# A change to a kernel

A Trainium2 kernel in raw Bass. Each change is traced through the code before it is run; then its result is given, and at the end why.

## The inputs

The reference program's inputs, by name, type and shape:

~~~text
L0_attn_a_x: float32 [8, 256, 128]
L0_attn_a_Wq: float32 [128, 128]
L0_attn_a_bq: float32 [128]
L0_attn_a_Wk: float32 [128, 128]
L0_attn_a_bk: float32 [128]
L0_attn_a_Wv: float32 [128, 128]
L0_attn_a_bv: float32 [128]
L0_attn_a_Wo: float32 [128, 128]
L0_attn_a_bo: float32 [128]
L0_attn_b_Wq: float32 [128, 128]
L0_attn_b_Wk: float32 [128, 128]
L0_attn_b_Wv: float32 [128, 128]
L0_attn_b_Wo: float32 [128, 128]
L0_ffn_ln1_w: float32 [128]
L0_ffn_ln1_b: float32 [128]
L0_ffn_ln2_w: float32 [128]
L0_ffn_ln2_b: float32 [128]
L0_ffn_w_qkv: float32 [128, 384]
L0_ffn_b_qkv: float32 [384]
L0_ffn_w_o: float32 [128, 128]
L0_ffn_b_o: float32 [128]
L0_ffn_w_gate: float32 [128, 8]
L0_ffn_w1: float32 [8, 128, 512]
L0_ffn_b1: float32 [8, 512]
L0_ffn_w2: float32 [8, 512, 128]
L0_ffn_b2: float32 [8, 128]
~~~

## The kernel

This version passes the check below. Parts that the changes do not touch are left out, as marked.

~~~python
import concourse.bass as bass
from concourse import mybir
from contextlib import ExitStack
F32 = mybir.dt.float32
F32R = mybir.dt.float32r
U32 = mybir.dt.uint32
ALU = mybir.AluOpType
ACT = mybir.ActivationFunctionType
AX = mybir.AxisListType
P = 128
D = 128
NB = 8
T = 256
TT = T // P
NT = NB * TT
H = 16
HD = D // H
SL = 32
HG = P // SL
NG = H // HG
NP = H // 2
SHIFT = 27
E = 8
FF = 512
FC = FF // P
BLK = 512
NBLK = NB * T // BLK
BT = BLK // P
EPS = 1e-5
SCALE = float(HD) ** -0.5
LAYERS = ["rope", "ffn", "cov", "ffn"]
EXP_SCALE = {"rope": SCALE, "ffn": SCALE, "cov": 1.0 / HD}
KB = 3
ROUND = float(1 << 23)
VB = 4
NFOLD = 1
HB = NB // 2
# ... lines 38 to 43 stand in the diff
XG = 4
GROUP = [(half * NTL + i, min(XG, NTL - i)) for half in range(2) for i in range(0, NTL, XG)]
NGRP = len(GROUP)
GROUP_OF = {first: q for q, (first, _) in enumerate(GROUP)}
class Event:
    def __init__(self, sem, per):
        self.sem = sem
        self.per = per if isinstance(per, dict) else {k: per for k in LAYERS}
    def after(self, layer, b, k=None):
        per = self.per.get(LAYERS[layer], 0)
        return sum(NB * self.per.get(LAYERS[l], 0) for l in range(layer)) + b * per + (per if k is None else k)
class BlockEvent:
    def __init__(self, sem, per, n=NBLK):
        self.sem = sem
        self.per = per
        self.n = n
    def after(self, ph, j, k=None):
        return (ph * self.n + j) * self.per + (self.per if k is None else k)
def need(eng, event, layer, b, k=None):
    v = event.after(layer, b, k)
    if v > 0:
        eng.wait_ge(event.sem, v)
class Bank:
    def __init__(self):
        self.free = None
    def take(self, eng):
        if self.free is not None:
            need(eng, *self.free)
    def give(self, event, layer, b, k=None):
        self.free = (event, layer, b, k)
class Ring:
    def __init__(self, n):
# ... lines 76 to 87 stand in the diff
    ctx = ExitStack()
    with ctx:
        def sb(name, shape, dt=F32):
            return ctx.enter_context(nc.sbuf_tensor(name, shape, dt))
        def sb2(name, shape):
            at = -(-nc.sbuf_base // 32) * 32
            rounded = sb(name, shape, F32R)
            return rounded, nc.alloc_sbuf_tensor_at(name + "_32", shape, F32, offset=at)
        def sem(name):
            return ctx.enter_context(nc.semaphore(name))
        def event(name, per):
            return Event(sem(name), per)
        X = sb("X", [P, NB, TT, D])
        Hs = sb("Hs", [P, NB, TT, D])
        w_o = {k: sb(f"w_o_{k}", [P, D]) for k in ("rope", "ffn", "cov")}
        b_qkv = {k: sb(f"b_qkv_{k}", [P, 3, D]) for k in ("rope", "ffn")}
        b_o = {k: sb(f"b_o_{k}", [P, D]) for k in ("rope", "ffn")}
# ... lines 105 to 129 left out
        R1 = sb("R1", [P, 3, TT, H, HD])
# ... lines 131 to 134 left out
        KQ = sb("KQ", [P, 2, KB, NG, T], F32R)
# ... lines 136 to 139 left out
        Pr = sb("Pr", [P, 2, HG, TT, T])
# ... lines 141 to 154 left out
        Yb = sb("Yb", [P, NY, D])
        Yg = sb("Yg", [P, NYG, D])
        OH = sb("OH", [P, NT, 2, E])
        SH = sb("SH", [P, NT, 2])
        sortc = sb("sortc", [P, 3 * P + E + E * E + NTL])
# ... lines 160 to 162 left out
        tile_no = sortc[:, 3 * P + E + E * E:3 * P + E + E * E + NTL]
# ... lines 164 to 168 left out
        rank = sb("rank", [P, GROUPS, E])
        place = sb("place", [P, GROUPS])
        SLOT = sb("SLOT", [P, 2, GROUPS], U32)
        past = sb("past", [P, NTL, E])
        npast = sb("npast", [P, NTL])
# ... lines 174 to 179 stand in the diff
        gap = sb("gap", [P, BT])
        second = sb("second", [P, BT])
        denom = sb("denom", [P, BT])
        pick = sb("pick", [P, BT, E])
        WE = sb("WE", [P, NT, E])
        WT = sb("WT", [E, 2, BT, P])
        bankE = ctx.enter_context(nc.psum_tensor("bankE", [P, HG, TT, T], F32))
        bankR = ctx.enter_context(nc.psum_tensor("bankR", [P, 3, 512], F32))
        bankO = ctx.enter_context(nc.psum_tensor("bankO", [P, 512], F32))
# ... lines 189 to 202 left out
        y_out = [sem(f"y_out{k}") for k in range(NY)]
        y_in = [sem(f"y_in{k}") for k in range(NYG)]
# ... lines 205 to 225 left out
        raw = event("raw", H)
# ... lines 227 to 230 left out
        scores = event("scores", H)
        exped = event("exped", H)
        pv = event("pv", NG)
        pv_copied = event("pv_copied", 2)
# ... lines 235 to 240 left out
        wo = event("wo", 1)
        res = event("res", 1)
        ln3_stats = event("ln3_stats", {"ffn": 4})
        u_ready = event("u_ready", {"ffn": 7})
        uT = event("uT", ffn_only)
# ... lines 246 to 251 stand in the diff
        gate_exp = BlockEvent(sem("gate_exp"), 1)
        ranked = BlockEvent(sem("ranked"), 2, 2)
        sorted_ = BlockEvent(sem("sorted"), 13, 2)
        x_turned = BlockEvent(sem("x_turned"), 1, NGRP)
        x_copied = BlockEvent(sem("x_copied"), 1, NGRP)
        hid = BlockEvent(sem("hid"), 1, NAT)
        hid_act = BlockEvent(sem("hid_act"), FC, NAT)
        expert = BlockEvent(sem("expert"), 1, NAT)
        evacuated = BlockEvent(sem("evacuated"), 1, NAT)
        mixed = BlockEvent(sem("mixed"), 2 * TT, NB)
        weT = BlockEvent(sem("weT"), 1)
        weT_copied = BlockEvent(sem("weT_copied"), 1)
        b2mix = BlockEvent(sem("b2mix"), 1)
# ... lines 265 to 270 stand in the diff
            return bankE[:, ring_e.place[key]].rearrange("p k q -> p (k q)")
        def dve_bank(*key):
            return bankR[:, ring_r.place[key]]
        def sequences(ph, s):
            return [(2 * ph + x // NB, x % NB) if 0 <= x < 2 * NB else None for x in range(s - 5, s + 1)]
        STEPS = 2 * NB + 5
# ... lines 277 to 285 left out
        def group_at(at):
            return GROUP_OF.get(at + XG + 2) if at % NTL + XG + 2 < NTL else None
# ... lines 288 to 294 left out
        ring_e, ring_r = Ring(HG), Ring(3)
        block = ctx.enter_context(nc.Block())
        @block.sync
        def _(sp):
            xin = d["x"].rearrange("b (t p) d -> p b t d", p=P)
            for b in range(NB):
                sp.dma_start(X[:, b], xin[:, b]).then_inc(in_x[b], 16)
            sp.dma_start(w_gate[:], d["w_gate"]).then_inc(in_ffn, 16)
            sp.dma_start(w_qkv["ffn"][:], d["w_qkv_ffn"]).then_inc(in_ffn, 16)
            sp.dma_start(w_o["ffn"][:], d["w_o_ffn"]).then_inc(in_ffn, 16)
            sp.dma_start(b_qkv["ffn"][:], d["b_qkv_ffn"]).then_inc(in_ffn, 16)
            sp.dma_start(b_o["ffn"][:], d["b_o_ffn"]).then_inc(in_ffn, 16)
            sp.dma_start(lncols[:], d["lncols"]).then_inc(in_ffn, 16)
            sp.dma_start(w_qkv["cov"][:], d["w_qkv_cov"]).then_inc(in_cov, 16)
            sp.dma_start(w_o["cov"][:], d["w_o_cov"]).then_inc(in_cov, 16)
            sp.dma_start(w2[:], d["w2"].rearrange("e (c p) d -> p (e c) d", p=P)).then_inc(in_moe, 16)
            sp.dma_start(b2[:], d["b2"]).then_inc(in_moe, 16)
            sp.dma_start(iota[:], d["iota"]).then_inc(in_moe, 16)
            sp.dma_start(sortc[:], d["sortc"]).then_inc(in_moe, 16)
            sp.wait_ge(zero_set, 1)
            for half in range(2):
                sp.dma_start(sorted_u[half].rearrange("(i p) d -> p i d", p=P),
                             Yg[:, 0:1, :].broadcast_to([P, NTL, D])).then_inc(zeroed, 16)
            def set_shift(layer, b, half):
                need(sp, mT_copied, layer, b, half + 1)
                for g in range(2):
                    sp.dma_start(QT[SHIFT:P:SL, kq(layer, b), 2 * half + g, :].bitcast(U32),
                                 MT[HG * g:HG * g + HG, b % 2, half, :].bitcast(U32)).then_inc(shifted[half].sem, 16)
            def load_x(ph, q):
                half, i = divmod(GROUP[q][0], NTL)
                n, k = GROUP[q][1], (ph * NGRP + q) % NXG
                if i == 0:
                    sp.wait_ge(scattered[half], 16 * GROUPS * (ph + 1))
# ... lines 328 to 330 left out
            def load_w(ph, at):
                half, i = divmod(at, NTL)
                k = (ph * NAT + at) % NW
                if i == 0:
                    need(sp, sorted_, ph, half)
                e = sp.value_load(EID[0:1, half, i:i + 1], min_val=0, max_val=E - 1)
                need(sp, hid_act, ph, at - NW)
                sp.dma_start(W1[:, k], d["w1b"][bass.ds(e, 1)].rearrange("o p f -> (o p) f")).then_inc(w1_in[k], 16)
            for ph in range(2):
# ... lines 340 to 343 left out
                    if m:
                        set_shift(*m, 0)
                for at in range(NW):
                    load_w(ph, at)
                for q in range(2 * NXG):
                    load_x(ph, q)
# ... lines 350 to 355 stand in the diff
                        for q in range(NGRP // 2, NGRP // 2 + 2 * NXG):
                            load_x(ph, q)
# ... lines 358 to 363 stand in the diff
        def _(pe):
            mm = nc.tensor.matmul
            turn = nc.tensor.transpose
            def head_rows(layer, b, h):
                return slice(SL * (h % HG), SL * (h % HG) + SL), kq(layer, b), h // HG
            def do_scores(layer, b, i):
                if i % 4 == 0:
                    need(pe, shifted[i // 4], layer, b)
                for h in (2 * i, 2 * i + 1):
                    ring_e.take(pe, ("S", layer, b, h))
                    rows, kb, g = head_rows(layer, b, h)
                    for z in range(TT):
                        k = mm(act_bank("S", layer, b, h)[:, z * T:z * T + T], KT[rows, kb, g, z * P:z * P + P],
                               QT[rows, kb, g, :], start=True, stop=True)
                    k.then_inc(scores.sem, 1)
                    ring_e.give(("S", layer, b, h), exped, layer, b, h + 1)
            def do_raw(layer, b, i):
                if i == 0:
                    need(pe, qT_copied, layer, b)
                for h in (2 * i, 2 * i + 1):
                    ring_r.take(pe, ("raw", layer, b, h))
                    rows, kb, g = head_rows(layer, b, h)
# ... lines 386 to 388 left out
                    k.then_inc(raw.sem, 1)
                    ring_r.give(("raw", layer, b, h), maxed, layer, b, h + 1)
            def do_pv(layer, b, g, kc):
# ... lines 392 to 402 left out
                if kc == TT - 1:
                    k.then_inc(pv.sem, 1)
# ... lines 405 to 423 left out
            def do_proj(layer, b):
# ... lines 425 to 430 left out
                for t in range(TT):
# ... lines 432 to 435 left out
                    mm(dst, ZT[:, 1, tok], w_hi[kind][:], start=False, stop=True).then_inc(proj.sem, 1)
# ... lines 437 to 496 left out
            def do_fold():
# ... lines 498 to 500 left out
                mm(dve_bank("fold")[:, 0:3 * D], lnb1[:], w_qkv["ffn"][:], start=True, stop=True).then_inc(fold, 1)
# ... lines 502 to 576 left out
            def do_rank(ph, half, part):
                own = OH[:, half * HB * TT:(half + 1) * HB * TT].rearrange("p n k e -> p (n k e)")
                if part == 0:
                    need(pe, gated, ph, 2 * half + 1)
                    ring_r.take(pe, ("totals", ph, half))
                    mm(dve_bank("totals", ph, half)[:, 0:P], own, ones, start=True, stop=True).then_inc(ranked.sem, 1)
                    ring_r.give(("totals", ph, half), sorted_, ph, half, 1)
                else:
                    need(pe, sorted_, ph, half, 1)
                    ring_r.take(pe, ("rank", ph, half))
                    bank = dve_bank("rank", ph, half)
                    mm(bank[:, P:P + E], totals[:], of_expert, start=True, stop=True)
                    mm(bank[:, 0:P], below, own, start=True, stop=False)
                    mm(bank[:, 0:P], totals[:], earlier_groups, start=False, stop=True).then_inc(ranked.sem, 1)
# ... lines 591 to 599 left out
            def hidden(ph, at):
# ... lines 601 to 605 left out
                ring_e.take(pe, ("hid", ph, at))
                for c in range(FC):
                    k = mm(act_bank("hid", ph, at)[:, c * P:c * P + P], W1[:, n % NW, c * P:c * P + P],
                           XTT[:, (ph * NGRP + q) % 2, j, :], start=True, stop=True)
                k.then_inc(hid.sem, 1)
                ring_e.give(("hid", ph, at), hid_act, ph, at)
            def outputs(ph, at):
                half, i = divmod(at, NTL)
                if i == 0:
                    need(pe, sorted_, ph, half)
                e = pe.value_load(EID[0:1, half, i:i + 1], min_val=0, max_val=E - 1)
                need(pe, hid_act, ph, at)
                ring_r.take(pe, ("out", ph, at))
                for c in range(FC):
                    k = mm(dve_bank("out", ph, at)[:, 0:D], G[:, (ph * NAT + at) % NGB, c, :],
                           w2[:, bass.ds(e * FC + c, 1), :].rearrange("p o d -> p (o d)"),
# ... lines 622 to 627 stand in the diff
                for t in range(BT):
                    k = turn(act_bank("weT", ph, j)[0:E, t * P:t * P + P], WE[:, j * BT + t, :], ident[:])
                k.then_inc(weT.sem, 1)
                ring_e.give(("weT", ph, j), weT_copied, ph, j)
            def do_b2(ph, j):
                need(pe, weT_copied, ph, j)
                ring_r.take(pe, ("b2", ph, j))
                for t in range(BT):
                    k = mm(dve_bank("b2", ph, j)[:, t * D:t * D + D], WT[:, j % 2, t, :], b2[:], start=True, stop=True)
                k.then_inc(b2mix.sem, 1)
                ring_r.give(("b2", ph, j), b2_added, ph, j)
# ... lines 639 to 668 left out
            def mixture(ph):
# ... lines 670 to 679 left out
                for half in range(2):
                    turn_x(ph, half * NGRP // 2)
                    turn_x(ph, half * NGRP // 2 + 1)
                    for at in range(half * NTL, half * NTL + LEAD):
                        hidden(ph, at)
                    for at in range(half * NTL, half * NTL + NTL):
                        if at % NTL + LEAD < NTL:
                            hidden(ph, at + LEAD)
                        outputs(ph, at)
# ... lines 689 to 694 stand in the diff
            pe.wait_ge(w_rope, 3)
            for ph in range(2):
                for s in own_steps(ph):
                    if ph == 0 and s == 8:
                        pe.wait_ge(in_moe, 4 * 16)
                    if ph == 0 and s == 3:
                        pe.wait_ge(in_rope2, 4 * 16)
# ... lines 702 to 707 stand in the diff
            act.dma_start(ident[:], d["ident"]).then_inc(in_rope, 16)
            act.dma_start(b_qkv["rope"][:], d["b_qkv_rope"]).then_inc(in_rope, 16)
            act.dma_start(ropeA[:], d["ropeA"]).then_inc(in_rope2, 16)
            act.dma_start(ropeB[:], d["ropeB"]).then_inc(in_rope2, 16)
            act.dma_start(w_o["rope"][:], d["w_o_rope"]).then_inc(in_rope2, 16)
# ... lines 713 to 715 left out
            def do_exp(layer, b, i):
                for h in (2 * i, 2 * i + 1):
                    need(act, scores, layer, b, h + 1)
                    need(act, pv, layer, b, h // HG - 1)
                    nc.scalar.activation(Pr[:, (h // HG) % 2, h % HG],
                                         act_bank("S", layer, b, h).rearrange("p (k q) -> p k q", k=TT), ACT.Exp,
                                         scale=EXP_SCALE[LAYERS[layer]]).then_inc(exped.sem, 1)
            def do_pv(layer, b, half):
                need(act, pv, layer, b, 2 * half + 2)
                if half == 0:
                    need(act, outT, layer, b, 0)
                copy(OT[:, half, :], bankO[:, half * T:half * T + T]).then_inc(pv_copied.sem, 1)
            def do_mT(layer, b, half):
# ... lines 729 to 732 left out
                copy(MT[:, b % 2, half, :], act_bank("mT", layer, b, half)[0:2 * HG, 0:T]).then_inc(mT_copied.sem, 1)
# ... lines 734 to 758 left out
            def do_onT(layer, b):
                need(act, onT, layer, b)
                need(act, wo, layer, b, 0)
                copy(OnT[:], act_bank("onT", layer, b)[:, 0:T]).then_inc(onT_copied.sem, 1)
# ... lines 763 to 814 left out
            def do_weT(ph, j):
# ... lines 816 to 818 left out
                copy(WT[:, j % 2], act_bank("weT", ph, j)[0:E, :].rearrange("e (t p) -> e t p", t=BT)).then_inc(
# ... lines 820 to 838 left out
            def store(ph, at):
                half, i = divmod(at, NTL)
                k = (ph * NAT + at) % NY
                if ph and i == 0:
                    need(act, mixed, ph - 1, HB * half + HB - 1)
                need(act, evacuated, ph, at)
                act.dma_start(sorted_y[half][i * P:i * P + P, :], Yb[:, k]).then_inc(y_out[k], 16)
# ... lines 846 to 864 left out
            def mixture(ph):
# ... lines 866 to 870 left out
                for half in range(2):
                    for x in range(2):
                        copy_x(ph, half * NGRP // 2 + x)
                        hidden(ph, half * NTL + x)
                    if half:
                        for at in range(NTL - LAG, NTL):
                            store(ph, at)
                    for at in range(half * NTL, half * NTL + NTL):
                        if at % NTL + 2 < NTL:
# ... lines 880 to 892 stand in the diff
                mixture(ph)
        @block.vector
        def _(dve):
            v = nc.vector
            tt = v.tensor_tensor
            vones = Vx[:].rearrange("p v t (r k j) s -> p (v t r) k j s", r=2, k=2)
            v.memset(Vx[:], 0.0).then_inc(ready_dve, 1)
            dve.wait_ge(in_rope, 3 * 16)
            v.tensor_copy(ident_r[:].rearrange("p (x q) -> p x q", x=2),
                          ident[:].unsqueeze(1).broadcast_to([P, 2, P])).then_inc(w_rope, 1)
            v.tensor_copy(w_hi["rope"][:], w_qkv["rope"][:]).then_inc(w_rope, 1)
            dve.wait_ge(w_rope, 2)
            tt(w_lo["rope"][:], w_qkv["rope"][:], as32(w_hi["rope"][:]), ALU.subtract).then_inc(w_rope, 1)
# ... lines 906 to 933 left out
            def do_proj(layer, b):
# ... lines 935 to 938 left out
                for t in range(TT):
# ... lines 940 to 943 left out
                    else:
                        tt(dst, src, b_qkv[kind][:], ALU.add).then_inc(proj_copied.sem, 1)
# ... lines 946 to 955 left out
            def rotate(layer, b, c, x):
# ... lines 957 to 959 left out
                own, table = ((R1, ropeA), (R2, ropeB))[x]
                tt(flat(own[:, c:c + 1]), rope_operands(heads(QKV[:, c:c + 1]))[x], flat(table[:, c:c + 1]),
                   ALU.mult).then_inc(roped.sem, 1)
            def turn(layer, b, part):
                if LAYERS[layer] == "cov":
                    qk, sq = heads(QKV[:, 0:2]), R1[:, 0:2].rearrange("p c t h x -> p (c t h) x")
                    if part == 0:
                        need(dve, proj_copied, layer, b)
                        v.scalar_tensor_tensor(sq, qk, 1.0 / (HD - 1), qk, ALU.mult, ALU.mult).then_inc(squared.sem, 1)
                    else:
                        need(dve, squared, layer, b, 1)
                        v.tensor_reduce(hsq[:], sq, AX.X, ALU.add).then_inc(squared.sem, 1)
            def do_max(layer, b, i):
                for h in (2 * i, 2 * i + 1):
                    need(dve, raw, layer, b, h + 1)
                    v.tensor_reduce(M[:, b % 2, :, h], dve_bank("raw", layer, b, h).rearrange("p (t k) -> p t k", t=TT),
                                    AX.X, ALU.max, negate=True).then_inc(maxed.sem, 1)
            def divide(layer, b):
# ... lines 978 to 985 left out
                for k in range(2):
                    at_k = k * (HD + 1)
                    tt(on[:, :, k], o[:, :, :, at_k:at_k + HD],
                       rd[:, :, k].unsqueeze(3).broadcast_to([P, 2 * TT, HG, HD]), ALU.mult).then_inc(divided.sem, 1)
            def residual(layer, b):
# ... lines 991 to 993 left out
                tt(dst[:, b], dve_bank("wo", layer, b)[:, 0:T].rearrange("p (t d) -> p t d", t=TT), dst[:, b],
                   ALU.add).then_inc(res.sem, 1)
# ... lines 996 to 1000 left out
            def do_fold():
                dve.wait_ge(fold, 1)
                tt(b_qkv["ffn"][:].rearrange("p c d -> p (c d)"), dve_bank("fold")[:, 0:3 * D],
                   b_qkv["ffn"][:].rearrange("p c d -> p (c d)"), ALU.add).then_inc(folded.sem, 1)
            def centre_w():
                dve.wait_ge(in_cov, 2 * 16)
                w = w_qkv["cov"][:, 0:2 * D].rearrange("p (h x) -> p h x", x=HD)
                v.tensor_reduce(wmean[:], w, AX.X, ALU.add).then_inc(w_cov, 1)
                dve.wait_ge(w_cov, 1)
                v.tensor_scalar(wmean[:], wmean[:], 1.0 / HD, None, ALU.mult).then_inc(w_cov, 1)
                dve.wait_ge(w_cov, 2)
                tt(w, w, wmean[:].unsqueeze(2).broadcast_to([P, 2 * H, HD]), ALU.subtract).then_inc(w_cov, 1)
            def late(p):
# ... lines 1014 to 1074 left out
            def choose(ph, j):
# ... lines 1076 to 1081 left out
                for t in range(BT):
                    v.max(top[:, t, :], lg[:, t, :]).then_inc(gated.sem, 1)
                for t in range(BT):
                    need(dve, gated, ph, j, t + 1)
                    v.max_index(idx[:, t, :], top[:, t, :], lg[:, t, :]).then_inc(gated.sem, 1)
                tt(gap[:], top[:, :, 1], top[:, :, 0], ALU.subtract).then_inc(gated.sem, 1)
            def weigh(ph, j):
# ... lines 1089 to 1096 left out
                v.tensor_scalar(denom[:], second[:], 1.0, None, ALU.add).then_inc(gated.sem, 1)
                need(dve, gated, ph, j, k)
                tt(OH[:, js, 0, :], io, across(idx[:, :, 0]), ALU.is_equal).then_inc(gated.sem, 1)
                tt(OH[:, js, 1, :], io, across(idx[:, :, 1]), ALU.is_equal).then_inc(gated.sem, 1)
                need(dve, gated, ph, j, k + 1)
                v.reciprocal(SH[:, js, 0], denom[:]).then_inc(gated.sem, 1)
                need(dve, gated, ph, j, k + 4)
                tt(SH[:, js, 1], SH[:, js, 0], second[:], ALU.mult).then_inc(gated.sem, 1)
                if ph:
                    need(dve, weT, ph - 1, j)
                tt(we, OH[:, js, 0, :], across(SH[:, js, 0]), ALU.mult).then_inc(gated.sem, 1)
                need(dve, gated, ph, j, k + 5)
                tt(pick[:], OH[:, js, 1, :], across(SH[:, js, 1]), ALU.mult).then_inc(gated.sem, 1)
                need(dve, gated, ph, j, k + 7)
                tt(we, we, pick[:], ALU.add).then_inc(gated.sem, 1)
            def copy_totals(ph, half):
                need(dve, ranked, ph, half, 1)
                v.tensor_copy(totals[:], dve_bank("totals", ph, half)[:, 0:P]).then_inc(sorted_.sem, 1)
            def count_tiles(ph, half):
                bank = dve_bank("rank", ph, half)
                def done(x):
                    need(dve, sorted_, ph, half, x)
# ... lines 1119 to 1121 left out
                v.tensor_scalar(ntiles[:, 0], bank[:, P:P + E], 1.0 / P, (P - 1) / (2.0 * P), ALU.mult,
                                ALU.add).then_inc(sorted_.sem, 1)
                done(2)
                v.tensor_scalar(ntiles[:, 1], ntiles[:, 0], ROUND, ROUND, ALU.add, ALU.subtract).then_inc(sorted_.sem, 1)
                done(3)
                tt(upto_n[:], ntiles[:, 1].unsqueeze(1).broadcast_to([P, E, E]), upto, ALU.mult).then_inc(sorted_.sem, 1)
                done(4)
                v.tensor_reduce(last[:], upto_n[:], AX.X, ALU.add).then_inc(sorted_.sem, 1)
                done(5)
                tt(first[:], last[:], ntiles[:, 1], ALU.subtract).then_inc(sorted_.sem, 1)
            def place_rows(ph, half):
                bank = dve_bank("rank", ph, half)
                def done(x):
                    need(dve, sorted_, ph, half, x)
                done(6)
                v.scalar_tensor_tensor(rank[:], first[:].unsqueeze(1).broadcast_to([P, GROUPS, E]), float(P),
                                       bank[:, 0:P].rearrange("p (g e) -> p g e", e=E), ALU.mult,
                                       ALU.add).then_inc(sorted_.sem, 1)
                done(7)
                tt(rank[:], rank[:], OH[:, half * HB * TT:(half + 1) * HB * TT].rearrange("p n k e -> p (n k) e"),
                   ALU.mult).then_inc(sorted_.sem, 1)
                done(8)
                v.tensor_reduce(place[:], rank[:], AX.X, ALU.add).then_inc(sorted_.sem, 1)
                done(9)
                v.tensor_copy(SLOT[:, half], place[:]).then_inc(sorted_.sem, 1)
            def name_experts(ph, half):
                def done(x):
                    need(dve, sorted_, ph, half, x)
                tt(past[:], tile_no.unsqueeze(2).broadcast_to([P, NTL, E]),
                   last[:].unsqueeze(1).broadcast_to([P, NTL, E]), ALU.is_ge).then_inc(sorted_.sem, 1)
                done(11)
                v.tensor_reduce(npast[:], past[:], AX.X, ALU.add).then_inc(sorted_.sem, 1)
                done(12)
                v.tensor_scalar(EID[:, half], npast[:], float(E - 1), None, ALU.min).then_inc(sorted_.sem, 1)
            xt = X[:].rearrange("p b t d -> p (b t) d").rearrange("p (j t) d -> p j t d", j=NBLK)
            def add_b2(ph, j):
                need(dve, b2mix, ph, j)
# ... lines 1159 to 1170 stand in the diff
                    for k in range(2):
                        n = (ph * NB + b) * 2 * TT + 2 * t + k
# ... lines 1173 to 1179 stand in the diff
                if i == 1:
                    do_gate(layer, NB - 2)
                if i == 2:
                    do_gate(layer, NB - 1)
                    choose(ph, 3)
# ... lines 1185 to 1194 left out
            def fill(layer, i):
# ... lines 1196 to 1198 left out
                if i in (12, 18):
                    do_proj(layer, i // 18)
                    turn(layer, i // 18, 0)
                    turn(layer, i // 18, 1)
                if 16 <= i <= 22:
                    do_max(layer, 0, i - 16)
                if i in (19, 22):
                    combine(0, (i - 13) // 3)
                    norm_in(layer, (i - 13) // 3)
            def mixture(ph):
# ... lines 1209 to 1211 left out
                add_b2(ph, 1)
                residual(layer, NB - 1)
                norm3_in(layer, NB - 1)
                for at in range(NAT):
                    evacuate(ph, at)
# ... lines 1217 to 1227 stand in the diff
                        centre_w()
                    if ph == 0 and s == 0:
                        norm_in(0, 0)
                    step(*sequences(ph, s), sequences(ph, s + 1)[5])
                mixture(ph)
        @block.gpsimd
        def _(pool):
            g = nc.gpsimd
            g.memset(halves[:], -0.5).then_inc(ready_pool, 1)
            g.memset(Yg[:, 0], 0.0).then_inc(zero_set, 1)
            g.memset(as32(Kst[:]), 0.0).then_inc(ready_pool, 1)
            g.memset(as32(Qst[:]), 0.0).then_inc(ready_pool, 1)
            pool.wait_ge(ready_pool, 2)
            g.memset(as32(Kst[:, :, :, SHIFT:SHIFT + 1]), 1.0).then_inc(ready_pool, 1)
            def moments(ev, layer, b, mv, sm, k):
                g.tensor_scalar(sm[:, 0], mv[:, :, 1], EPS, None, ALU.add).then_inc(ev.sem, 1)
# ... lines 1244 to 1246 left out
                g.tensor_scalar(sm[:, 2], sm[:, 1], -1.0, None, ALU.mult).then_inc(ev.sem, 1)
                need(pool, ev, layer, b, k + 3)
                g.tensor_tensor(sm[:, 3], mv[:, :, 0], sm[:, 2], ALU.mult).then_inc(ev.sem, 1)
                need(pool, ev, layer, b, k + 4)
            def normalise(ev, dst, src, sm):
                for t in range(TT):
                    g.tensor_scalar(dst[:, t, :], src[:, t, :], sm[:, 1, t:t + 1], sm[:, 3, t:t + 1],
                                    ALU.mult, ALU.add).then_inc(ev.sem, 1)
            def norm(layer, b):
# ... lines 1256 to 1262 left out
                if kind == "ffn":
                    g.tensor_tensor(sm[:, 4], mv[:, :, 1], sm[:, 1], ALU.mult).then_inc(ev.sem, 1)
                    need(pool, ev, layer, b, 7)
                    g.tensor_tensor(sm[:, 5], sm[:, 4], sm[:, 1], ALU.mult).then_inc(ev.sem, 1)
                    need(pool, ev, layer, b, 8)
                    g.tensor_scalar(sm[:, 6], sm[:, 5], EPS, None, ALU.add).then_inc(ev.sem, 1)
# ... lines 1269 to 1271 left out
                    for t in range(TT):
                        g.tensor_scalar(Z[:, t, :], Y[:, t, :], sm[:, 7, t:t + 1], 1.0,
                                        ALU.mult, ALU.mult).then_inc(ev.sem, 1)
# ... lines 1275 to 1281 left out
                g.tensor_tensor(Zhl[:, b % 2, 1], Z[:], as32(Zhl[:, b % 2, 0]), ALU.subtract).then_inc(ev.sem, 1)
                if kind != "cov":
# ... lines 1284 to 1286 left out
                    g.tensor_tensor(dst, src, b_o[kind][:].unsqueeze(1).broadcast_to([P, TT, D]),
                                    ALU.add).then_inc(ev.sem, 1)
# ... lines 1289 to 1291 left out
            def rotated(layer, b, c):
                need(pool, roped, layer, b, {1: 2, 0: 4, 2: 6}[c])
                r1, r2 = (r[:, c].rearrange("p t h x -> p (t h x)") for r in (R1, R2))
                g.tensor_tensor(r1, r1, r2, ALU.add).then_inc(stacked.sem, 1)
# ... lines 1296 to 1298 left out
            def stack_k(layer, b, beside=None):
# ... lines 1300 to 1312 left out
                g.tensor_tensor(ks[:, :, HD:2 * HD], kv, as32(ks[:, :, 0:HD]), ALU.subtract).then_inc(ev.sem, 1)
                if beside:
                    gather(*beside)
                if kind == "cov":
                    need(pool, squared, layer, b)
                    hk = hsq[:, STH:2 * STH].unsqueeze(2)
                    g.tensor_copy(ks[:, :, 24:28].rearrange("p n (r y) -> p n r y", y=2)[:, :, :, 0],
                                  hk.broadcast_to([P, STH, 2])).then_inc(ev.sem, 1)
                    need(pool, ev, layer, b, k + 3)
                    g.tensor_tensor(ks[:, :, 25:26], hk, as32(ks[:, :, 24:25]), ALU.subtract).then_inc(ev.sem, 1)
            def stack_q(layer, b):
# ... lines 1324 to 1333 left out
                g.tensor_tensor(qs[:, :, 2 * HD:3 * HD], qv, as32(qs[:, :, 0:HD]), ALU.subtract).then_inc(ev.sem, 1)
                if kind == "cov":
                    hq = hsq[:, 0:STH].unsqueeze(2)
                    g.tensor_copy(qs[:, :, 24:26], hq.broadcast_to([P, STH, 2])).then_inc(ev.sem, 1)
                    need(pool, ev, layer, b, k + 3)
                    g.tensor_tensor(qs[:, :, 26:27], hq, as32(qs[:, :, 24:25]), ALU.subtract).then_inc(ev.sem, 1)
# ... lines 1340 to 1356 left out
            def unrope(layer, b):
                if LAYERS[layer] == "rope":
# ... lines 1359 to 1361 left out
                    for x, (dst, table) in enumerate(((O1, ropeA), (O2, ropeB))):
                        g.tensor_tensor(dst[:].rearrange("p t h (u w) -> p (t h) u w", u=2),
                                        on[:, :, :, x].unsqueeze(2).broadcast_to([P, TT * H, 2, HD // 2]),
                                        table[:, 0].rearrange("p t h (u w) -> p (t h) u w", u=2),
                                        ALU.mult).then_inc(unroped.sem, 1)
                    need(pool, unroped, layer, b)
                    g.tensor_tensor(O1[:].rearrange("p t h x -> p (t h x)"), O1[:].rearrange("p t h x -> p (t h x)"),
                                    O2[:].rearrange("p t h x -> p (t h x)"), ALU.add).then_inc(unroped_sum.sem, 1)
            def close(layer, b):
                if LAYERS[layer] == "ffn":
# ... lines 1372 to 1374 left out
                    if layer == 3:
                        need(pool, uT, 1, b)
                        pool.wait_ge(scattered[b // HB], 16 * GROUPS)
                    normalise(ev, U[:, b], Hs[:, b], lnsmall3)
                    g.tensor_tensor(X[:, b], X[:, b], Hs[:, b], ALU.add).then_inc(ev.sem, 1)
            def scatter(ph, half, part=range(GROUPS)):
                layer = 2 * ph + 1
                if 0 in part:
                    need(pool, sorted_, ph, half, 10)
                    need(pool, u_ready, layer, HB * half + HB - 1, 6)
# ... lines 1385 to 1388 left out
                for n in part:
                    if half:
                        need(pool, evacuated, ph, PACE_AT + 4 * n // 5)
                    elif n in PACE:
                        need(pool, exped, layer, *PACE[n])
                    b, t = divmod(half * HB * TT + n // 2, TT)
                    g.indirect_dma_start(sorted_u[half][:, :],
                                         bass.IndirectOffsetOnAxis(ap=SLOT[:, half, n:n + 1], axis=0),
                                         U[:, b, t, :], None).then_inc(scattered[half], 16)
# ... lines 1398 to 1409 stand in the diff
                    if n >= NYG:
# ... lines 1411 to 1417 stand in the diff
                g.tensor_copy(lnb1[:], lncols[:, 1:2].broadcast_to([P, P])).then_inc(ready_pool, 1)
            def split_ffn():
                pool.wait_ge(fold, 1)
                g.tensor_scalar(w_qkv["ffn"][:], w_qkv["ffn"][:], lncols[:, 0:1], 1.0, ALU.mult, ALU.mult).then_inc(w_ffn, 1)
                pool.wait_ge(w_ffn, 1)
                g.tensor_copy(w_hi["ffn"][:], w_qkv["ffn"][:]).then_inc(w_ffn, 1)
                pool.wait_ge(w_ffn, 2)
                g.tensor_tensor(w_lo["ffn"][:], w_qkv["ffn"][:], as32(w_hi["ffn"][:]), ALU.subtract).then_inc(w_ffn, 1)
            def split_cov():
# ... lines 1427 to 1429 left out
                g.tensor_tensor(w_lo["cov"][:], w_qkv["cov"][:], as32(w_hi["cov"][:]), ALU.subtract).then_inc(w_cov, 1)
            def clear_cov():
                pool.wait_ge(kT.sem, 3 * NB * 2)
                pool.wait_ge(qT.sem, 3 * NB * 2)
                for st in (Kst, Qst):
                    g.memset(as32(st[:, :, :, 3 * HD:SHIFT]), 0.0).then_inc(ready_pool, 1)
# ... lines 1436 to 1466 left out
            for ph in range(2):
                for s in range(STEPS):
                    if ph == 0 and s == 2:
                        g.tensor_scalar(w_o["rope"][:], w_o["rope"][:], -1.0, None, ALU.mult).then_inc(ready_pool, 1)
# ... lines 1471 to 1490 left out
def kernel(**inputs):
# ... lines 1492 to 1495 left out
    def rows(a):
        return np.ascontiguousarray(np.tile(a.reshape(1, -1), (P, 1)))
    theta = (10000.0 ** (-np.arange(0, HD, 2, dtype=np.float32)[None, :] / HD)).astype(np.float32)
    freqs = np.arange(T, dtype=np.float32)[:, None] * theta
    table = np.concatenate([np.cos(freqs), np.sin(freqs)], axis=-1).astype(np.float32)
# ... lines 1501 to 1504 left out
    a = {
        "x": i["L0_attn_a_x"],
        "w_qkv_rope": np.concatenate([i["L0_attn_a_Wq"].T, i["L0_attn_a_Wk"].T, i["L0_attn_a_Wv"].T], axis=1),
        "w_o_rope": i["L0_attn_a_Wo"].T,
        "b_qkv_rope": rows(np.concatenate([i["L0_attn_a_bq"], i["L0_attn_a_bk"], i["L0_attn_a_bv"]])),
        "b_o_rope": rows(i["L0_attn_a_bo"]),
        "w_qkv_cov": np.concatenate([i["L0_attn_b_Wq"].T, i["L0_attn_b_Wk"].T, i["L0_attn_b_Wv"].T], axis=1),
        "w_o_cov": i["L0_attn_b_Wo"].T,
        "w_qkv_ffn": i["L0_ffn_w_qkv"],
        "w_o_ffn": i["L0_ffn_w_o"],
        "b_qkv_ffn": rows(i["L0_ffn_b_qkv"]),
        "b_o_ffn": rows(i["L0_ffn_b_o"]),
        "lncols": np.stack([i["L0_ffn_ln1_w"], i["L0_ffn_ln1_b"], i["L0_ffn_ln2_w"], i["L0_ffn_ln2_b"]], axis=1),
        "w_gate": i["L0_ffn_w_gate"],
        "w1b": np.concatenate([i["L0_ffn_w1"], i["L0_ffn_b1"].reshape(E, FC, P).transpose(0, 2, 1)], axis=2),
        "w2": i["L0_ffn_w2"],
        "b2": i["L0_ffn_b2"],
        "ident": np.eye(P, dtype=np.float32),
        "iota": rows(np.arange(E, dtype=np.float32)),
        "sortc": np.concatenate([np.triu(np.ones((P, P)), 1),
# ... lines 1525 to 1530 stand in the diff
    for k in ("b_qkv_rope", "b_qkv_ffn"):
        a[k] = a[k].reshape(P, 3, D)
    nc = bacc.Bacc("TRN2", target_bir_lowering=False, num_devices=1)
    arrays, args = {}, {}
    for name, x in a.items():
        x = np.ascontiguousarray(x)
# ... lines 1537 to 1542 left out
~~~

## The check

Each version is built for the chip and then run in the instruction-level simulator with its race detector on. The run must end, and the outputs must be finite and agree with the reference within bounds. A version can fail by a data race, a semaphore race, a deadlock, NaN or inf, wrong values, a read of memory that it has not written, or a refusal by the build. The simulator fills memory that was never written with NaN and refuses most reads of bytes that still belong to an earlier tile.

## Change 1, to the kernel above

~~~diff
--- before.py
+++ after.py
@@ -38,6 +38,9 @@
 GROUPS = HB * TT * 2
 NTL = (GROUPS * P + E * (P - 1)) // P
 NAT = 2 * NTL
+LT = 6
+K0 = NTL - LT
+FLOOR = 1.5 * (1 << 23)
 LEAD = 3
 LAG = 4
 NXG, NW, NGB, NY, NYG = 2, 7, 5, 6, 8
@@ -76,12 +79,17 @@
         self.banks = [Bank() for _ in range(n)]
         self.turn = 0
         self.place = {}
+        self.held = set()
     def take(self, eng, key):
+        while self.turn % len(self.banks) in self.held:
+            self.turn += 1
         i = self.turn % len(self.banks)
         self.turn += 1
         self.place[key] = i
         self.banks[i].take(eng)
         return i
+    def hold(self, eng, key):
+        self.held.add(self.take(eng, key))
     def give(self, key, event, layer, b, k=None):
         self.banks[self.place[key]].give(event, layer, b, k)
 def build(nc, d, out):
@@ -174,6 +182,9 @@
         EID = sb("EID", [P, 2, NTL], U32)
         sorted_u = [nc.dram_tensor(f"sorted_u{k}", (NTL * P, D), F32).ap() for k in range(2)]
         sorted_y = [nc.dram_tensor(f"sorted_y{k}", (NTL * P, D), F32).ap() for k in range(2)]
+        SLOT_STORED = sb("SLOT_STORED", [P, GROUPS], U32)
+        stored_weight = sb("stored_weight", [P, GROUPS])
+        row_table = sb("row_table", [P, 2 * LT])
         LG = sb("LG", [P, NB, TT, E])
         top = sb("top", [P, BT, E])
         idx = sb("idx", [P, BT, E], U32)
@@ -246,6 +257,13 @@
         uT_copied = event("uT_copied", ffn_only)
         gate = event("gate", ffn_only)
         gate_copied = event("gate_copied", ffn_only)
+        toks_in = sem("toks_in")
+        late_rows = sem("late_rows")
+        table = BlockEvent(sem("table"), 1, 1)
+        table_copied = BlockEvent(sem("table_copied"), 1, 1)
+        turned_back = sem("turned_back")
+        unsorted = sem("unsorted")
+        unsorted_added = sem("unsorted_added")
         folded = BlockEvent(sem("folded"), NFOLD)
         GAPS = 2 * BT + 1
         gated = BlockEvent(sem("gated"), GAPS + 8)
@@ -265,6 +283,13 @@
         b2_added = BlockEvent(sem("b2_added"), 1)
         def as32(ap):
             return ap.bitcast(F32)
+        small = R1[:].rearrange("p c t h x -> p (c t h x)")
+        tile_of, row_of, stored = small[:, 0:GROUPS], small[:, GROUPS:2 * GROUPS], small[:, 2 * GROUPS:3 * GROUPS]
+        here = small[:, 3 * GROUPS:3 * GROUPS + GROUPS * LT].rearrange("p (n i) -> p n i", i=LT)
+        marks = small[:, 3 * GROUPS + GROUPS * LT:3 * GROUPS + 3 * GROUPS * LT].rearrange("p (n i) -> p n i", i=2 * LT)
+        rowmark = Pr[:, 0].rearrange("p j t q -> p (j t q)").rearrange("p (n r) -> p n r", r=P)
+        toks = Pr[:, 1].rearrange("p j t q -> p (j t q)")[:, 0:HB * T + GROUPS]
+        back = KQ[:].rearrange("p a k g t -> p (a k g t)").rearrange("p (i q) -> p i q", i=LT)
         def kq(layer, b):
             return (layer * NB + b) % KB
         def act_bank(*key):
@@ -350,6 +375,9 @@
                 for at in range(NAT):
                     if at + NW < NAT:
                         load_w(ph, at + NW)
+                    if ph and at == 2:
+                        need(sp, pv, 3, NB - 1)
+                        sp.dma_start(toks, d["toks"]).then_inc(toks_in, 16)
                     if group_at(at - 1) is not None and group_at(at - 1) % (NGRP // 2) < NGRP // 2 - NXG:
                         load_x(ph, group_at(at - 1) + NXG)
                     if at == NTL - 3:
@@ -358,6 +386,8 @@
             dst = out.rearrange("b (t p) d -> p b t d", p=P)
             for b in range(NB):
                 need(sp, mixed, 1, b)
+                if b >= HB:
+                    sp.wait_ge(unsorted_added, b - HB + 1)
                 sp.dma_start(dst[:, b], X[:, b]).then_inc(out_done, 16)
             sp.wait_ge(out_done, NB * 16)
         @block.tensor
@@ -622,6 +652,27 @@
                            start=(c == 0), stop=(c == FC - 1))
                 k.then_inc(expert.sem, 1)
                 ring_r.give(("out", ph, at), evacuated, ph, at)
+            def make_table():
+                pe.wait_ge(late_rows, 8)
+                ring_r.take(pe, ("table",))
+                for n in range(GROUPS):
+                    k = mm(dve_bank("table")[:, 0:2 * LT], rowmark[:, n, :], marks[:, n, :],
+                           start=(n == 0), stop=(n == GROUPS - 1))
+                k.then_inc(table.sem, 1)
+                ring_r.give(("table",), table_copied, 0, 0)
+            def turn_back(i):
+                if i == 0:
+                    need(pe, pv_copied, 3, NB - 1)
+                    ring_r.hold(pe, ("back",))
+                n = NAT + NTL + K0 + i
+                pe.wait_ge(turned_back, i + 1)
+                need(pe, evacuated, 1, NTL + K0 + i)
+                for q in range(HB * TT):
+                    bank = bankO if q < BT else dve_bank("back")
+                    k = mm(bank[:, q % BT * D:q % BT * D + D], as32(back[:, i, q * P:q * P + P]), Yb[:, n % NY],
+                           start=(i == 0 and q % BT == 0), stop=(i == LT - 1 and q % BT == BT - 1))
+                    if i == LT - 1 and q % BT == BT - 1:
+                        k.then_inc(unsorted, 1)
             def do_weT(ph, j):
                 need(pe, gated, ph, j)
                 ring_e.take(pe, ("weT", ph, j))
@@ -689,6 +740,10 @@
                         if group_at(at) is not None:
                             turn_x(ph, group_at(at))
                         drain(ph, at)
+                        if ph and at == 10:
+                            make_table()
+                        if ph and at > NTL + K0:
+                            turn_back(at - 1 - NTL - K0)
                         if ph == 0:
                             fill(layer + 1, at - NTL)
             pe.wait_ge(in_rope, 3 * 16)
@@ -702,6 +757,7 @@
                         pe.wait_ge(ready_pool, 5)
                     step(*sequences(ph, s))
                 mixture(ph)
+            turn_back(LT - 1)
         @block.scalar
         def _(act):
             act.dma_start(w_qkv["rope"][:], d["w_qkv_rope"]).then_inc(in_rope, 16)
@@ -880,13 +936,20 @@
                             hidden(ph, at + 2)
                         if group_at(at) is not None:
                             copy_x(ph, group_at(at))
-                        if at % NTL >= LAG:
+                        late = at - NTL - K0 if ph else -1
+                        if at % NTL >= LAG and late < 0:
                             store(ph, at - LAG)
+                        if late == 0:
+                            store(ph, at - LAG)
+                            store(ph, at - LAG + 1)
+                        if late in (1, 2):
+                            store(ph, at - LAG + 1)
                         drain(ph, at)
                         if ph == 0:
                             fill(layer + 1, at - NTL)
-                for at in range(NAT - LAG, NAT):
-                    store(ph, at)
+                if ph == 0:
+                    for at in range(NAT - LAG, NAT):
+                        store(ph, at)
             for ph in range(2):
                 for s in own_steps(ph):
                     step(*sequences(ph, s))
@@ -1159,12 +1222,63 @@
                 need(dve, u_ready, 2 * ph + 1, 2 * j + 1)
                 tt(xt[:, j], dve_bank("b2", ph, j).rearrange("p (t d) -> p t d", t=BT), xt[:, j],
                    ALU.add).then_inc(b2_added.sem, 1)
+            own_weight = SH[:, HB * TT:NT, :].rearrange("p n k -> p (n k)")
+            def over_tiles(c):
+                return c.unsqueeze(2).broadcast_to([P, GROUPS, LT])
+            def find_late():
+                def done(x):
+                    dve.wait_ge(late_rows, x)
+                need(dve, sorted_, 1, 1)
+                need(dve, gated, 1, 3)
+                v.tensor_scalar(tile_of, place[:], 1.0 / P, (1.0 - P) / (2.0 * P), ALU.mult, ALU.add).then_inc(late_rows, 1)
+                done(1)
+                v.tensor_scalar(tile_of, tile_of, FLOOR, FLOOR, ALU.add, ALU.subtract).then_inc(late_rows, 1)
+                done(2)
+                v.scalar_tensor_tensor(row_of, tile_of, -float(P), place[:], ALU.mult, ALU.add).then_inc(late_rows, 1)
+                tt(here, over_tiles(tile_of), tile_no[:, K0:NTL].unsqueeze(1).broadcast_to([P, GROUPS, LT]),
+                   ALU.is_equal).then_inc(late_rows, 1)
+                dve.wait_ge(toks_in, 16)
+                done(4)
+                tt(marks[:, :, 0:LT], here, over_tiles(toks[:, HB * T:HB * T + GROUPS]), ALU.mult).then_inc(late_rows, 1)
+                tt(marks[:, :, LT:2 * LT], here, over_tiles(own_weight), ALU.mult).then_inc(late_rows, 1)
+            def mark_rows(part):
+                need(dve, pv, 3, NB - 1)
+                ns = slice(part * GROUPS // 2, (part + 1) * GROUPS // 2)
+                tt(rowmark[:, ns, :], toks[:, 0:P].unsqueeze(1).broadcast_to([P, GROUPS // 2, P]),
+                   row_of[:, ns].unsqueeze(2).broadcast_to([P, GROUPS // 2, P]), ALU.is_equal).then_inc(late_rows, 1)
+            def weigh_stored():
+                v.tensor_scalar(SLOT_STORED[:], place[:], float(K0 * P - 1), None, ALU.min).then_inc(late_rows, 1)
+                tt(stored, tile_no[:, K0 - 1:K0].broadcast_to([P, GROUPS]), tile_of, ALU.is_ge).then_inc(late_rows, 1)
+                dve.wait_ge(late_rows, 10)
+                tt(stored_weight[:], stored, own_weight, ALU.mult).then_inc(late_rows, 1)
+            def copy_table():
+                need(dve, table, 0, 0)
+                v.tensor_copy(row_table[:], dve_bank("table")[:, 0:2 * LT]).then_inc(table_copied.sem, 1)
+            def mark_tokens(i):
+                need(dve, table_copied, 0, 0)
+                if i == 0:
+                    need(dve, scores, 3, NB - 1)
+                    need(dve, raw, 3, NB - 1)
+                v.tensor_scalar(back[:, i, :], toks[:, 0:HB * T], row_table[:, i:i + 1], None,
+                                ALU.is_equal).then_inc(turned_back, 1)
+            def add_unsorted(b):
+                dve.wait_ge(unsorted, (b - HB) // 2 + 1)
+                need(dve, mixed, 1, b)
+                bank = bankO if b < HB + HB // 2 else dve_bank("back")
+                at = (b % 2) * TT * D
+                tt(X[:, b], bank[:, at:at + TT * D].rearrange("p (t d) -> p t d", t=TT), X[:, b],
+                   ALU.add).then_inc(unsorted_added, 1)
             def evacuate(ph, at):
                 n = ph * NAT + at
                 need(dve, expert, ph, at)
                 if n >= NY:
                     dve.wait_ge(y_out[n % NY], 16 * (n // NY))
-                v.tensor_copy(Yb[:, n % NY], dve_bank("out", ph, at)[:, 0:D]).then_inc(evacuated.sem, 1)
+                i = at - NTL - K0
+                if ph and i >= 0:
+                    v.tensor_scalar(Yb[:, n % NY], dve_bank("out", ph, at)[:, 0:D], row_table[:, LT + i:LT + i + 1],
+                                    None, ALU.mult).then_inc(evacuated.sem, 1)
+                else:
+                    v.tensor_copy(Yb[:, n % NY], dve_bank("out", ph, at)[:, 0:D]).then_inc(evacuated.sem, 1)
             def combine(ph, b):
                 need(dve, b2_added, ph, b // 2)
                 for t in range(TT):
@@ -1173,7 +1287,12 @@
                         dve.wait_ge(y_in[n % NYG], 16 * (n // NYG + 1))
                         if k:
                             need(dve, mixed, ph, b, 2 * t + 1)
-                        v.scalar_tensor_tensor(X[:, b, t, :], Yg[:, n % NYG], SH[:, b * TT + t, k:k + 1], X[:, b, t, :],
+                        weight = SH[:, b * TT + t, k:k + 1]
+                        if ph and b >= HB:
+                            at = ((b - HB) * TT + t) * 2 + k
+                            dve.wait_ge(late_rows, 11)
+                            weight = stored_weight[:, at:at + 1]
+                        v.scalar_tensor_tensor(X[:, b, t, :], Yg[:, n % NYG], weight, X[:, b, t, :],
                                                ALU.mult, ALU.add).then_inc(mixed.sem, 1)
             def drain(ph, i):
                 layer = 2 * ph + 1
@@ -1217,11 +1336,26 @@
                     drain(ph, at)
                     if ph == 0:
                         fill(layer + 1, at - NTL)
-                    if ph and at - NTL in (9, 13, 17, 21):
-                        combine(ph, (at - NTL - 9) // 4)
+                    if ph:
+                        if at == 6:
+                            find_late()
+                        if at in (7, 8):
+                            mark_rows(at - 7)
+                        if at == 9:
+                            weigh_stored()
+                        if at == 11:
+                            copy_table()
+                        if at in (12, 14, 16, 18, 20, 22):
+                            mark_tokens((at - 12) // 2)
+                    if ph and at - NTL in (9, 13, 16, 19):
+                        combine(ph, (9, 13, 16, 19).index(at - NTL))
+                    if ph and at - NTL in (K0 + 3, K0 + 5):
+                        combine(ph, HB + (at - NTL - K0 - 3) // 2)
                 if ph:
+                    for b in range(HB + 2, NB):
+                        combine(ph, b)
                     for b in range(HB, NB):
-                        combine(ph, b)
+                        add_unsorted(b)
             for ph in range(2):
                 for s in own_steps(ph):
                     if ph == 0 and s == 6:
@@ -1398,12 +1532,15 @@
             def gather(ph, b, parts=range(2 * TT)):
                 half = b // HB
                 if b % HB == 0 and 0 in parts:
-                    stored = ph * NAT + NTL * half + NTL
+                    stored = ph * NAT + NTL * half + (K0 if ph and half else NTL)
                     for k in range(NY):
                         pool.wait_ge(y_out[k], 16 * len(range(k, stored, NY)))
                 for x in parts:
                     n = (ph * NB + b) * 2 * TT + x
-                    if ph and half == 0:
+                    if ph and half:
+                        need(pool, evacuated, ph, NTL + K0 + ((b - HB) * 2 * TT + x) // 3)
+                        pool.wait_ge(late_rows, 9)
+                    elif ph:
                         need(pool, evacuated, ph, NTL + 2 + b * 2 * TT + x)
                     elif b < 2:
                         need(pool, evacuated, ph, NTL + 2 + b * (2 * TT + 1) + x)
@@ -1411,7 +1548,9 @@
                         pool.wait_ge(mixed.sem, n - NYG + 1)
                     at = (b % HB) * 2 * TT + x
                     g.indirect_dma_start(Yg[:, n % NYG], None, sorted_y[half][:, :],
-                                         bass.IndirectOffsetOnAxis(ap=SLOT[:, half, at:at + 1], axis=0)).then_inc(
+                                         bass.IndirectOffsetOnAxis(
+                                             ap=(SLOT_STORED[:, at:at + 1] if ph and half
+                                                 else SLOT[:, half, at:at + 1]), axis=0)).then_inc(
                         y_in[n % NYG], 16)
             def prepare_ffn():
                 pool.wait_ge(in_ffn, 6 * 16)
@@ -1525,6 +1664,8 @@
                                  np.kron(np.triu(np.ones((GROUPS, GROUPS)), 1), np.eye(E)), np.ones((P, P)),
                                  np.tile(np.eye(E), (GROUPS, 1)), rows(np.tril(np.ones((E, E)))),
                                  rows(np.arange(NTL))], axis=1).astype(np.float32),
+        "toks": np.concatenate([rows(np.arange(HB * T)),
+                                np.arange(P)[:, None] + P * (np.arange(GROUPS)[None, :] // 2)], axis=1).astype(np.float32),
         "ropeA": spread(np.concatenate([cos, sin], axis=-1)),
         "ropeB": spread(np.concatenate([-sin, cos], axis=-1)),
     }
~~~

### Trace

1. Hunks in order.
- Constants: LT, K0, FLOOR.
- `Ring`: a `held` set; `take` skips held banks; `hold` is added.
- SBUF: `SLOT_STORED`, `stored_weight`, `row_table` (64 + 64 + 48 bytes per partition).
- Semaphores: `toks_in`, `late_rows`, `table`, `table_copied`, `turned_back`, `unsorted`, `unsorted_added`.
- Views: `small` on R1, `rowmark` and `toks` on Pr, `back` on KQ.
- SP: a `toks` load at 2; output of b >= 4 waits `unsorted_added`.
- PE: `make_table` at 10, `turn_back` from 41 and once after the loop.
- ACT: `store` re-paced, the last six tiles not stored.
- DVE: table building, weighted `evacuate`, new `combine` times, `add_unsorted`.
- Pool: `gather` with clamped slots and new paces. Host: `toks`.

2. Sizes. GROUPS = 16, NTL = 3064 // 128 = 23, NAT = 46, K0 = 17. The late tiles are at 40..45, n = 86..91. R1 holds 3·2·16·8 = 768 values; `marks` ends at 48 + 288 = 336. Pr[:, 0] holds 2048 = 16·128; `toks` needs 1040 of 2048. KQ holds 2·3·4·256 = 6144 = 6·1024. All views fit. SBUF growth is 176 bytes before padding and the total cannot be formed.

3. Are the borrowed bytes free? `toks` waits `need(sp, pv, 3, NB - 1)`, and so does `mark_rows`; pv is Pr's printed reader and layer 3 is the last layer. `back` waits for scores and raw of (3, 7), the readers of KT and QT. R1 is printed for rope rotation and for cov's squares on DVE, both from earlier layers. Uses in left-out lines are not visible. On the printed lines this closes.

4. `late_rows` counts: tile_of 1, floor 2, row_of 3, here 4, marks 5 and 6, rowmark 7 and 8, SLOT_STORED 9, stored 10, stored_weight 11. Each same-engine read has its wait: `done(1)`, `done(2)`, `done(4)`, `dve.wait_ge(late_rows, 10)`. `mark_rows` reads row_of after `done(4)` and toks after `toks_in`. PE waits 8, Pool 9, combine 11. Only DVE increments, so no other increment can satisfy a wait.

5. Arithmetic. For place = 128k + r the scaled value is k + r/128 − 127/256, within 0.497 of k; adding 1.5·2^23 rounds to k, including k = 0 where the value is negative. row_of is then r. The table matmul gives, for row r of late tile i, a token id below 1024 and its weight; padding rows get token 0 with weight 0. Host column n is p + 128·(n // 2), matching group order (tile, k). Can a padding row carry NaN? `sorted_u` is zeroed in full and later written only with U rows, so the product is 0.

6. Could `find_late` deadlock? It waits on `need(dve, sorted_, 1, 1)`, which DVE itself increments. `choose(ph, 3)` stands in drain at i == 2; the calls of weigh, copy_totals, place_rows and name_experts for half 1 lie in left-out lines. If they came after at 6 the kernel would hang. The printed lines do not decide this; scattering half 1 before load_x at 20 suggests an early sort. Another wait, `toks_in`, is issued by SP at 2 after load_w(9), which needs hid_act of 2. PE runs `hidden` for 2 ahead of outputs(0), so no cycle appears.

7. `make_table` on PE at 10 waits late_rows 8, which DVE reaches at 8 after evacuate(8); PE has issued outputs(10) by then. The table bank is freed by copy_table at DVE 11. Counting only the outputs, out11 and out12 use the other banks and out13 waits for that copy, which needs only expert 11. No cycle. `evacuate` reads row_table after `need(dve, table_copied, 0, 0)` already ran on DVE.

8. Held bank. turn_back(0) runs after outputs(41). If outs 39, 40, 41 sit on banks 0, 1, 2, the hold takes 0 once out39 is evacuated; out42 takes 1, out43 takes 2, out44 skips 0 and takes 1. Never is every bank held. DVE's `dve_bank("back")` finds the place because the tensor block is traced first.

9. Accumulation. `start=(i == 0 and q % BT == 0)` clears a whole 2 KiB bank once; q = 1..3 then find bits clear, overwrite at i = 0 and add afterwards. This is the idiom the Trainium skill's PSUM page allows: `first_mm` only on the first matmul in the bank, with disjoint columns. Four 128-column pieces fill 512 fp32 exactly. bankO was released by `need(pe, pv_copied, 3, NB - 1)`. Both operands are fp32: `as32(back)` and Yb, and 0 and 1 survive rounding.

10. Yb slots. n = 86..91 use slots 2, 3, 4, 5, 0, 1. evacuate for n = 86 needs 14 stores to slot 2 (2, 8, ..., 80); n = 91 needs 15 to slot 1 (1, ..., 85). ACT stores 35 at 39, then 36 and 37 at 40, 38 at 41, 39 at 42, so n = 85 is the last. Each needed store exists and is issued ahead of its evacuation in a non-circular order: store(39) needs evacuate(39), evacuate(45) needs store(39). Late slots are not rewritten afterwards, so PE's reads are safe.

11. Gather. `stored` is 46 + 23 + 17 = 86: slot 0 waits 15 stores, slot 1 waits 15, slot 2 waits 14, agreeing with step 10. Clamped rows end at 2175, the last row of tile 16, which is stored; the weight there is 0 because 16 >= tile_of fails. Paces: b = 4 needs evacuated 40..41, b = 5 41..42, b = 6 42..43, b = 7 44..45. Yg reuse: n = 48 needs mixed 41; n = 52 needs 45, from combine(3) at 42; n = 56 needs 49, from combine(4) at 43; n = 60 needs 53, from combine(5) at 45. For half 0, b = 3 gathers by evacuated 40 and combines at 42. Pool's call order is left out; these waits form no cycle in batch order.

12. End. turn_back(5) stands after the phase loop and waits evacuated 45. `unsorted` rises at q = 3 and q = 7 of i = 5; add_unsorted waits 1 for b = 4, 5 on bankO and 2 for b = 6, 7. PE then writes only the other bank while DVE reads bankO, so no bank conflict. `need(dve, mixed, 1, b)` orders the X update, and SP waits `unsorted_added` b − 3 before output.

13. Operand rules. Each DVE operation has at most one PSUM tensor; pointer scalars are fp32 [P, 1] in SBUF; Pool and DMA touch no new PSUM. The U32 output of SLOT_STORED follows the same legal form as a float input converted on write, with nonnegative integers.

14. Nothing printed fails. The riskiest new access is the interleaved accumulation in the held bank and bankO, closed by `start=(i == 0 and q % BT == 0)` together with the `held` skip. The remaining doubt is the left-out drain position of the half-1 sort against `find_late`, and unseen uses of the borrowed buffers. The forecast is a pass.

Verdict before the run: it passes the check (chance of passing: 77 in 100).

### Result

The version passed the check. It also gave the right result on a Trainium2 chip.

## Why change 1 passed

A near version deadlocked:

~~~text
DeadlockException: Deadlock detected!
simulate(): machine quiescent with 7 timeline(s) still parked — deadlock:
  Core 0: DVE waits for an instruction of its own.
  Core 0: DVE is stuck at I-19576 (TensorScalarPtr, kernel.py:1295): mixed (Sem202) is 37 and must be >= 41. DVE I-19576 (TensorScalarPtr, kernel.py:1295) would add 1, but DVE is stuck at it; 26 more instructions would add to it.
  Core 0: ACT is stuck at I-16770 (DMACopy, kernel.py:901): evacuated (Sem201) is 83 and must be >= 84. DVE I-19584 (TensorCopy, kernel.py:1281) would add 1, but comes 5 instructions after I-19576, where DVE is stuck; 8 more instructions would add to it.
[cut]
~~~

From that version to this one:

~~~diff
--- before.py
+++ after.py
@@ -671,6 +671,6 @@
                     bank = bankO if q < BT else dve_bank("back")
                     k = mm(bank[:, q % BT * D:q % BT * D + D], as32(back[:, i, q * P:q * P + P]), Yb[:, n % NY],
-                           start=(i == 0), stop=(i == LT - 1))
-                    if i == LT - 1 and q % TT:
+                           start=(i == 0 and q % BT == 0), stop=(i == LT - 1 and q % BT == BT - 1))
+                    if i == LT - 1 and q % BT == BT - 1:
                         k.then_inc(unsorted, 1)
             def do_weT(ph, j):
@@ -1263,5 +1263,5 @@
                                 ALU.is_equal).then_inc(turned_back, 1)
             def add_unsorted(b):
-                dve.wait_ge(unsorted, b - HB + 1)
+                dve.wait_ge(unsorted, (b - HB) // 2 + 1)
                 need(dve, mixed, 1, b)
                 bank = bankO if b < HB + HB // 2 else dve_bank("back")
@@ -1349,5 +1349,5 @@
                             mark_tokens((at - 12) // 2)
                     if ph and at - NTL in (9, 13, 16, 19):
-                        combine(ph, (at - NTL - 7) // 3 - (at == NTL + 19))
+                        combine(ph, (9, 13, 16, 19).index(at - NTL))
                     if ph and at - NTL in (K0 + 3, K0 + 5):
                         combine(ph, HB + (at - NTL - K0 - 3) // 2)
~~~

The easiest place to break was the order of `combine` in the second phase. `mixed` is one cumulative counter: `need(dve, mixed, ph, b, 2 * t + 1)` counts every earlier batch, and DVE itself makes the increments. So batches must be combined once each and in order. `combine(ph, (9, 13, 16, 19).index(at - NTL))` gives 0, 1, 2, 3; the later calls give 4, 5, then 6, 7.

The near version's formula gave 0, 2, 3, 3. Batch 0 left `mixed` at 36, and the first add of batch 2 made it 37. The next add waits for (8 + 2)·4 + 1 = 41, with batch 1's four increments missing, so DVE waits on itself. The message's 37 and 41 match. Its `evacuated` 83 is 46 + 37, meaning DVE stopped after evacuating tile 36, which is NTL + 13. ACT is a follower. The rule comes from the code and the message.

The other two differing places were not reached (not run). With `start=(i == 0)`, the Trainium skill's zero-region rule says each piece clears its whole bank's bits, so three of four pieces would lose their first term. `q % TT` would have released DVE while PE still wrote that bank. The passing lines clear once per bank and signal after each whole bank.

The trace in hindsight. The forecast was right. Step 11 decided most: it placed combine(3) at 42, combine(4) at 43 and combine(5) at 45, and checked the `mixed` values 41, 45, 49 and 53 for gather. It did not write out the four batch numbers or test DVE's own wait inside `combine`, which is where the near version stopped. Steps 9 and 12 closed the accumulation and whole-bank signal, the other two places that differ.

Step 6 left the half-1 sort's position open, and step 3 left unseen uses of R1, Pr and KQ open; both rested on left-out lines. The run settles that `find_late` does not hang and that the race detector saw no conflict there. The chip run gave the right result.

To carry over. When a change moves calls whose waits count a cumulative semaphore, list the index each call receives and check that every index occurs once, in the order the counter assumes.
